# A change to a kernel

A Trainium2 kernel in Tile for eight cores. Each change is traced through the code before it is run; then its result is given, and at the end why.

## The inputs

From the reference program:

~~~python
kernel_name = 'mk_adaln_d1_jaxref_r4_c38039'
~~~

The reference program's inputs, by name, type and shape, before any split over the cores:

~~~text
L0_attn_x: bfloat16 [8, 1024, 256]
L0_attn_W_in: bfloat16 [768, 256]
L0_attn_W_out: bfloat16 [256, 256]
L0_ffn_routing_W: bfloat16 [8, 256]
L0_ffn_expert_bias: bfloat16 [8]
L0_ffn_sW1: bfloat16 [256, 128]
L0_ffn_sb1: bfloat16 [128]
L0_ffn_sW2: bfloat16 [128, 256]
L0_ffn_sb2: bfloat16 [256]
L0_ffn_rW1: bfloat16 [8, 256, 128]
L0_ffn_rb1: bfloat16 [8, 128]
L0_ffn_rW2: bfloat16 [8, 128, 256]
L0_ffn_rb2: bfloat16 [8, 256]
L0_c: bfloat16 [8, 256]
L0_wmod: bfloat16 [256, 1536]
~~~

## The kernel

This version passes the check below. Parts that the changes do not touch are left out, as marked.

~~~python
import einops
import numpy as np
import concourse.tile as tile
from concourse import mybir
from concourse.kernels.custom_comms.operand import get_peer_info
from concourse.libnrt import PhysicalAddress
from concourse.replica_groups import logical_to_physical_core_id
F32 = mybir.dt.float32
BF = mybir.dt.bfloat16
F16 = mybir.dt.float16
A = mybir.AluOpType
AF = mybir.ActivationFunctionType
AX = mybir.AxisListType
ET = mybir.EngineType
CORES = ("core_a", "core_b", "hbm")
P = 128
def input_shard_spec():
    return {"L0_attn_x": (CORES, None, None), "L0_c": (CORES, None)}
def _root(arm):
    rank = arm.logical % 8
    root = logical_to_physical_core_id(arm.logical - rank, arm.node_id_4)
    return rank, get_peer_info(arm.pa, PhysicalAddress.from_phys(root % 128, node_id=arm.node_id_4))
def _kappa():
    j = np.arange(6, dtype=np.float32)
    alpha = (j + 1.0) ** (-1.5)
    tail = np.flip(np.cumsum(np.flip(alpha)))
    beta = np.concatenate([np.zeros(1, np.float32), tail[1:]])
    beta = (beta / beta.sum()).astype(np.float64)
    return [float(v) for v in (4 * beta[2], 4 * beta[4], beta[1], 16 * beta[3], beta[5])]
TABLES = {"s": "silu_and_others", "e": "natural_log_exp_and_others"}
class View:
    def __init__(self, lt, idx, chain):
        self.lt, self.idx, self.chain = lt, idx, chain
    def _n(self, f, c):
        return View(self.lt, f(self.idx), self.chain + [c])
    def __getitem__(self, k):
        return self._n(lambda a: a[k], lambda ap: ap[k])
    def rearrange(self, p, **kw):
        return self._n(lambda a: einops.rearrange(a, p, **kw), lambda ap: ap.rearrange(p, **kw))
    def unsqueeze(self, d):
        return self._n(lambda a: np.expand_dims(a, d), lambda ap: ap.unsqueeze(d))
    def to_broadcast(self, s):
        return self._n(lambda a: np.broadcast_to(a, s), lambda ap: ap.to_broadcast(s))
    @property
    def free(self):
        return int(np.prod(self.idx.shape[1:]))
    def span(self):
        i = self.idx
        return int(i.min()), int(i.max())
    def ap(self):
        r = self.lt.base
        for c in self.chain:
            r = c(r)
        return r
class LT:
    def __init__(self, tag, shape, dtype, name):
        self.tag, self.shape, self.dtype, self.name = tag, shape, dtype, name
        self.uses, self.log, self.base, self.slot = [], [], None, None
        n = int(np.prod(shape[1:]))
        self.n = n
        self.bank = 512 if dtype == F32 else 1024
        self.full = np.broadcast_to(np.arange(n, dtype=np.int32).reshape([1] + list(shape[1:])), shape)
    def __getitem__(self, k):
        return View(self, self.full, [])[k]
class Op:
    __slots__ = ("eng", "fn", "cost", "prio", "deps", "lts", "idx", "lat", "start", "end", "ndep", "succ", "tab", "name", "stage", "cols")
class Sched:
    LAT = 0.17
    def __init__(self):
        self.ops, self.tags, self.lts, self.base_prio, self.step = [], {}, [], 0.0, 0.0
        self.lt_psum = set()
    def tag(self, name, pool, bufs, n, dtype, psum=False):
        self.tags[name] = dict(pool=pool, bufs=bufs, n=n, dtype=dtype, psum=psum, tiles=[])
    def tile(self, tag, shape, dtype, name=None, pool=None):
        if tag not in self.tags:
            self.tag(tag, pool, 1, int(np.prod(shape[1:])), dtype)
        lt = LT(tag, list(shape), dtype, name or tag)
        self.lts.append(lt)
        return lt
    stage = None
    def at(self, prio, step=0.01, stage=None):
        self.stage = stage or prio
        self.base_prio, self.step = prio, step
    def add(self, eng, fn, cost, reads, writes, lat=None, name=None):
        o = Op()
        o.eng, o.fn, o.cost, o.lat = eng, fn, cost, self.LAT if lat is None else lat
        o.tab = None
        o.name, o.stage = name, self.stage
        o.prio = self.base_prio
        self.base_prio += self.step
        o.idx = len(self.ops)
        deps, lts = {}, []
        for v, w in [(v, False) for v in reads] + [(v, True) for v in writes]:
            lo, hi = v.span()
            for j, l2, h2, w2 in v.lt.log:
                if (w or w2) and lo <= h2 and l2 <= hi and j != o.idx:
                    deps[j] = deps.get(j, False) or w2
                elif w and w2 and eng == "PE" and self.ops[j].eng == "PE" and lo // v.lt.bank == l2 // v.lt.bank:
                    deps[j] = True
            if v.lt not in lts:
                lts.append(v.lt)
        for v, w in [(v, False) for v in reads] + [(v, True) for v in writes]:
            lo, hi = v.span()
            v.lt.log.append((o.idx, lo, hi, w))
        for t in lts:
            t.uses.append(o.idx)
        o.deps, o.lts = deps, lts
        self.ops.append(o)
        return o
    TICK = 3.413
    FILL = 1e9
    SWITCH = 0.5
    def count(self, t, cols):
        k = int(t / self.TICK)
        self.ticks[k] = self.ticks.get(k, 0) + cols
        self.cols.append((t, cols))
    def window(self, t):
        return sum(c for u, c in self.cols[-60:] if u > t - self.TICK)
    def pe_time(self, t, cols):
        warm = self.ticks.get(int(t / self.TICK) - 1, 0) >= 3060
        return cols / (1950.0 if warm else 1200.0)
    def schedule(self):
# ... lines 123 to 139 left out
        left = len(ops)
# ... lines 141 to 146 left out
        def head(n):
            q = queue[n]
            while q[0].slot is not None:
                q.pop(0)
            return q[0]
# ... lines 152 to 228 left out
        self.order = order
        self.span = max(o.end for o in order if isinstance(o, Op))
        self.nfill = sum(o is None for o in order)
        return self.span
    def emit(self):
        for n, t in self.tags.items():
            for k in range(t["bufs"]):
                t["tiles"].append(t["pool"].tile([P, t["n"]], t["dtype"], name=f"{n}_{k}"))
        for t in self.lts:
            if t.slot is None:
                continue
            g = self.tags[t.tag]
            b = g["tiles"][t.slot][:]
            if t.dtype != g["dtype"]:
                b = b.bitcast(t.dtype)
            b = b[0 : t.shape[0], 0 : t.n]
            if len(t.shape) > 2:
                names = "abcdef"[: len(t.shape) - 1]
                b = b.rearrange("p (" + " ".join(names) + ") -> p " + " ".join(names), **{c: s for c, s in zip(names, t.shape[1:])})
            t.base = b
        for o in self.order:
            if isinstance(o, str):
                self.load_table(TABLES[o])
            else:
                (o.fn if o else self.filler)()
class Eng:
    def __init__(self, sched, key, obj):
        self._s, self._k, self._o = sched, key, obj
# ... lines 257 to 264 left out
            def fn():
                a = [x.ap() if isinstance(x, View) else x for x in args]
                k = {n: (x.ap() if isinstance(x, View) else x) for n, x in kw.items()}
                getattr(obj, m)(*a, **k)
# ... lines 269 to 274 left out
def _cost(k, m, args, kw, out, reads, sch):
    ps = lambda v: isinstance(v, View) and sch.tags[v.lt.tag]["psum"]
# ... lines 277 to 282 left out
        mv = args[2] if m == "matmul" else args[1]
# ... lines 284 to 293 left out
    if k == "DVE":
        if m == "reciprocal":
            r = 6.3
        elif m in ("scalar_tensor_tensor", "tensor_reduce", "bn_stats", "max", "bn_aggr"):
# ... lines 298 to 300 left out
        elif m in ("tensor_tensor", "tensor_sub"):
# ... lines 302 to 304 left out
        return (r * n + 70) / 1e3, None
    if kw.get("op") == A.pow:
        return 0.35 + 0.16 * n, None
    r = {"tensor_tensor": 2.07 if allbf else 2.24, "tensor_scalar": 3.5, "tensor_copy": 0.95, "memset": 0.95}.get(m, 2.2)
    return (r * n + 70) / 1e3, None
OFF = {"PER": 16.83, "S0": -162.71, "S1": -73.42, "S2": -61.49, "S3": -5.09, "A10": -351.1, "A11": -184.15, "A12": -94.87, "A13": -93.61, "A20": -46.88, "A21": -22.49, "A22": 0.45, "A23": 25.49, "A30": -67.51, "A31": 52.99, "A32": 60.95, "A33": 99.25, "F10": -1.77, "F11": 58.84, "F12": 109.15, "F13": 99.64, "F20": -23.42, "F21": 79.8, "F22": 60.09, "F23": 100.05}
MODE = {"Pv": "DAGGG", "Sm": "HDHDH", "hn": "D"}
def build(ins, outs, nc, consts, send):
    R = Sched()
    R.EPS = 0.05
    sb, ps = "sb", "ps"
    kap = _kappa()
    clip = float(np.float32(1.0 - 1e-6))
    V, S, G, T = (Eng(R, k, o) for k, o in (("DVE", nc.vector), ("ACT", nc.scalar), ("Pool", nc.gpsimd), ("PE", nc.tensor)))
    D = Eng(R, "SP", nc.sync)
    DA = Eng(R, "ACT", nc.scalar)
# ... lines 321 to 324 left out
    def w(name, shape, dtype):
        return R.tile(name, shape, dtype, pool=sb)
    def psum(shape, dtype, name, tag="p"):
        return R.tile(tag, shape, dtype, name)
    def many(tag, bufs, shape, dtype):
        R.tag(tag, sb, bufs, int(np.prod(shape[1:])), dtype)
    x = w("x", [P, 8, 256], BF)
# ... lines 332 to 340 left out
    w1 = w("w1", [P, 2, 9, P], BF)
    w2 = w("w2", [P, 9, 256], BF)
# ... lines 343 to 364 left out
    D.dma_start(w2[:, 0:8, :], ins["L0_ffn_rW2"][:, :, :].rearrange("e h d -> h e d"))
    D.dma_start(w2[:, 8, :], ins["L0_ffn_sW2"][:, :])
    D.dma_start(x[:, 4:8, :], xsrc[:, 4:8, :])
    idb = cst[:, 2, :]
    half = w("half", [P, 2], F32)
    V.memset(half[:, 0:1], -0.5)
    V.memset(half[:, 1:2], 0.5)
    bm1 = w("bm1", [P, 4], F32)
    for n, v in enumerate((-1.0, -2.5, -0.75, -0.5)):
        V.memset(bm1[:, n : n + 1], v)
    brow = w("brow", [P, 768], F16)
    onesb = w("onesb", [P, P], F16)
    G.memset(onesb[:], 0.0)
    G.memset(onesb[0:3, :], 1.0)
    G.memset(onesb[32:35, :], 1.0)
    G.memset(brow[:], 0.0)
    SA = w("SA", [P, 10, 5, 32], F32)
    G.memset(SA[:, 0:2, :, :], 0.0)
    ones = w("ones", [P, P], F32)
    V.memset(ones[:], 1.0)
    KAP2 = w("KAP2", [P, 2, 5, 16], F32)
    for b in range(5):
        G.memset(KAP2[:, :, b, :], kap[b])
    onesq = ones
    I32 = w("I32", [P, P], F32)
    U32 = w("U32", [P, P], F32)
    L32 = w("L32", [P, P], F32)
    V.tensor_copy(I32[:], idb)
    def split3(dst, src, tmp):
        V.tensor_copy(dst[0], src)
        V.tensor_sub(tmp, src, dst[0])
        V.tensor_copy(dst[1], tmp)
        V.tensor_sub(tmp, tmp, dst[1])
        V.tensor_copy(dst[2], tmp)
# ... lines 399 to 405 left out
    def mods(m0, m1):
        mp = psum([P, 10, 3], F32, "mp")
        for m in range(m0, m1):
            for t in range(2):
                for k in range(2):
                    T.matmul(mp[:, 2 * m + t, :], wmod[:, k, m * 256 + t * P : m * 256 + t * P + P], sc3[:, :, k], start=(k == 0), stop=(k == 1))
        V.tensor_reduce(modc[:, 2 * m0 : 2 * m1], mp[:, 2 * m0 : 2 * m1, :], axis=AX.X, op=A.add)
    mods(0, 2)
    V.tensor_scalar(ca1, ca1, 1.0, None, op0=A.add)
    WT = w("WT", [P, 2, 768], BF)
# ... lines 416 to 436 left out
    CB = [R.tile(f"C{b}", [P, 512], F32) for b in range(3)]
# ... lines 438 to 447 left out
    V.tensor_scalar(cb1, cb1, 1.0, None, op0=A.add)
    def gate(dst, src, n, wd):
        a, s = w(f"ga_{n}", [P, wd], F32), w(f"gs_{n}", [P, wd], F32)
        S.activation(a[:], src, AF.Abs)
        V.tensor_scalar(a[:], a[:], 0.25, None, op0=A.max)
        V.tensor_scalar(s[:], src, 0.0, 2.0, op0=A.is_ge, op1=A.mult)
        V.scalar_tensor_tensor(dst, s[:], -1.0, a[:], op0=A.add, op1=A.mult)
# ... lines 455 to 481 left out
    def split2(dst, src):
        V.tensor_copy(dst[:, :, 0, :], src)
        V.tensor_tensor(tmp16[:], src, dst[:, :, 0, :], op=A.subtract)
        V.tensor_copy(dst[:, :, 1, :], tmp16[:])
# ... lines 486 to 522 left out
    b1 = w("b1", [P, 9], F32)
# ... lines 524 to 526 left out
    G.memset(b2g[:], 0.0)
    V.tensor_tensor(b2g[0:9, :], b2n[:], gbb[0:9, :], op=A.mult)
    sel = w("sel", [P, 8, P], BF)
    for e in range(8):
        G.tensor_copy(sel[:, e, :], cst[:, 2, e : e + 1].to_broadcast([P, P]))
    w2g = w("w2g", [P, 9, 256], BF)
    for e in (8, 0, 1, 2, 3, 4, 5, 6, 7):
        G.tensor_tensor(w2g[:, e, :], w2[:, e, :], gbb[:], op=A.mult)
    xT = w("xT", [P, 2, 1024], BF)
    oT = w("oT", [P, 2, 1024], BF)
    Cs = [CB[b // 2][:, (b % 2) * 256 : (b % 2) * 256 + 256] for b in range(5)]
    Cd = CB[2][:, 256:416]
    many("st", 2, [P, 2, 6], F32)
    many("mv", 2, [P, 2, 2], F32)
    many("rr", 2, [P, 2], F32)
    many("nm", 2, [P, 2], F32)
    many("Kb", 2, [P, 512], BF)
    many("hn", 2, [P, 512], F32)
    many("hi", 2, [P, 512], F16)
    many("lo", 2, [P, 512], F16)
    many("B", 2, [P, 5120], F32)
    many("Z", 1, [P, 1024], F32)
    many("um", 1, [P, 1024], F32)
    many("vb", 2, [P, 512], BF)
    many("Pv", 3, [P, 2560], BF)
    many("H", 3, [P, 512], F32)
    many("Sq", 2, [P, 160], F32)
    many("Qp", 2, [P, 2560], BF)
    many("dn", 2, [P, 160], F32)
    many("rd", 2, [P, 32], F32)
    many("o", 2, [P, 512], BF)
    many("r2", 2, [P, 2], F32)
    many("nm2", 2, [P, 2], F32)
# ... lines 560 to 564 left out
    for q in cfxs:
        G.memset(q[:], 0.0)
        G.memset(q[:, :, 8:9], 1.0)
    many("cfT", 2, [P, 256], BF)
    many("hd", 5, [P, 512], BF)
    many("mine", 2, [P, 512], BF)
    st8 = {}
    def stats(src, st, mv, t):
        V.bn_stats(st[:, t, :], src)
        V.bn_aggr(mv[:, t, :], st[:, t, :])
    def rsqrt(dst_, var, n):
        V.tensor_scalar(dst_, var, 1e-5, None, op0=A.add)
        G.tensor_tensor(dst_, dst_, half[:, 0:1].to_broadcast([P, n]), op=A.pow)
    fl = dict(skip_group_check=True)
    def A1(i):
        d = st8.setdefault(i, {})
        st = R.tile("st", [P, 2, 6], F32)
        mv = R.tile("mv", [P, 2, 2], F32)
        rr = R.tile("rr", [P, 2], F32)
        hn = R.tile("hn", [P, 2, 256], F32)
        hi = R.tile("hi", [P, 2, 256], F16)
        lo = R.tile("lo", [P, 2, 256], F16)
        for t in range(2):
            stats(x[:, 2 * i + t, :], st, mv, t)
        rsqrt(rr[:], mv[:, :, 1], 2)
        if MODE["hn"] == "A":
            nm = R.tile("nm", [P, 2], F32)
            V.scalar_tensor_tensor(nm[:], mv[:, :, 0], -1.0, rr[:], op0=A.mult, op1=A.mult)
        for t in range(2):
            if MODE["hn"] == "A":
                S.activation(hn[:, t, :], x[:, 2 * i + t, :], AF.Identity, scale=rr[:, t : t + 1], bias=nm[:, t : t + 1])
            else:
                V.tensor_scalar(hn[:, t, :], x[:, 2 * i + t, :], mv[:, t, 0:1], rr[:, t : t + 1], op0=A.subtract, op1=A.mult)
        hT = psum([P, 2, 256], F32, "hT")
        for t in range(2):
            for k in range(2):
                T.transpose(hT[:, k, t * P : (t + 1) * P], hn[:, t, k * P : (k + 1) * P], I32[:])
        for k in range(2):
            S.activation(hi[:, k, :], hT[:, k, :], AF.Copy, scale=ca1[:, k : k + 1])
            V.scalar_tensor_tensor(lo[:, k, :], hT[:, k, :], ca1[:, k : k + 1], hi[:, k, :], op0=A.mult, op1=A.subtract)
        d.update(hi=hi, lo=lo)
    def A2(i):
        d = st8[i]
        hi, lo = d["hi"], d["lo"]
        B = R.tile("B", [P, 5, 2, 512], F32)
        Z = R.tile("Z", [P, 2, 512], F32)
        um = R.tile("um", [P, 2, 512], F32)
        vb = R.tile("vb", [P, 2, 256], BF)
        for t in range(2):
            ts = slice(t * P, (t + 1) * P)
            qk = psum([P, 512], F32, "qk")
            T.matmul(qk[:], onesb[:], brow[:, 0:512], start=True, stop=False)
            for k in range(2):
                T.matmul(qk[:], hi[:, k, ts], WT[:, k, 0:512], start=False, stop=False)
                T.matmul(qk[:], lo[:, k, ts], WT[:, k, 0:512], start=False, stop=(k == 1))
            V.tensor_scalar(B[:, 2, t, :], qk[:], clip, -clip, op0=A.min, op1=A.max)
            S.activation(B[:, 0, t, :], B[:, 2, t, :], AF.Square)
        vp = psum([P, 2, 256], F32, "vp")
        for t in range(2):
            ts = slice(t * P, (t + 1) * P)
            T.matmul(vp[:, t, :], onesb[:], brow[:, 512:768], start=True, stop=False)
            for k in range(2):
                T.matmul(vp[:, t, :], hi[:, k, ts], WT[:, k, 512:768], start=False, stop=(k == 1))
        S.copy(vb[:], vp[:])
        S.activation(um[:], B[:, 0, :, :], AF.Identity, bias=bm1[:, 2:3])
        S.activation(Z[:], B[:, 0, :, :], AF.Square, scale=4.0, bias=bm1[:, 1:2])
        S.activation(B[:, 1, :, :], B[:, 0, :, :], AF.Square, scale=2.0, bias=bm1[:, 0:1])
        G.tensor_tensor(B[:, 3, :, :], um[:], B[:, 2, :, :], op=A.mult)
        V.scalar_tensor_tensor(B[:, 4, :, :], Z[:], -1.25, B[:, 2, :, :], op0=A.add, op1=A.mult)
        Pv = R.tile("Pv", [P, 5, 2, 256], BF)
        sl = slice(2 + 2 * i, 4 + 2 * i)
        for b in (2, 0, 1, 3, 4):
            if MODE["Pv"][b] == "A":
                Kb = R.tile("Kb", [P, 2, 256], BF)
                if b < 2:
                    S.activation(Kb[:], B[:, b, :, 256:512], AF.Identity, bias=bm1[:, 3:4])
                else:
                    S.copy(Kb[:], B[:, b, :, 256:512])
                V.tensor_tensor(Pv[:, b, :, :], Kb[:], vb[:], op=A.mult)
            elif b < 2:
                V.scalar_tensor_tensor(Pv[:, b, :, :], B[:, b, :, 256:512], -0.5, vb[:], op0=A.add, op1=A.mult)
            else:
                (G if MODE["Pv"][b] == "G" else V).tensor_tensor(Pv[:, b, :, :], B[:, b, :, 256:512], vb[:], op=A.mult)
            B4 = B[:, b, :, :].rearrange("p t (h d) -> p (t h) d", d=16)
            if MODE["Sm"][b] == "H":
                H = R.tile("H", [P, 64, 8], F32)
                G.tensor_tensor(H[:], B4[:, :, 0:8], B4[:, :, 8:16], op=A.add)
                V.tensor_reduce(SA[:, sl, b, :], H[:].rearrange("p (t h) d -> p t h d", t=2), axis=AX.X, op=A.add)
            else:
                V.tensor_reduce(SA[:, sl, b, :], B[:, b, :, :].rearrange("p t (h d) -> p t h d", d=16), axis=AX.X, op=A.add)
            if b < 2:
                V.tensor_scalar(SA[:, sl, b, :], SA[:, sl, b, :], -8.0, None, op0=A.add)
        Sq = R.tile("Sq", [P, 2, 5, 16], F32)
        G.tensor_tensor(Sq[:], SA[:, sl, :, 0:16], KAP2[:], op=A.mult)
        d.update(B=B, Pv=Pv, Sq=Sq)
    def XT(i):
        xp = psum([P, 2, 256], BF, "xTp")
        for k in range(2):
            for t in range(2):
                T.transpose(xp[:, k, t * P : (t + 1) * P], x[:, 2 * i + t, k * P : (k + 1) * P], idb)
        S.copy(xT[:, :, i * 256 : i * 256 + 256], xp[:])
    def A3(i):
        d = st8[i]
        B, Pv, Sq = d["B"], d["Pv"], d["Sq"]
        Qp = R.tile("Qp", [P, 2, 5, 256], BF)
        Sks = lambda a: SA[:, a : a + 2, :, 16:32]
        for t in range(2):
            j = 2 * i + t
            prev = (lambda b: Pv[:, b, 0, :]) if t else (lambda b: st8[i - 1]["Pv"][:, b, 1, :])
            for b in range(5):
                if j:
                    T.matmul(Cs[b], C16[:, b, 1, :], prev(b), start=False, stop=False, **fl)
                T.matmul(Cs[b], C16[:, b, 0, :], Pv[:, b, t, :], start=(j == 0 and b % 2 == 0), stop=True, **fl)
            V.scalar_tensor_tensor(Qp[:, t, 0:2, :], B[:, 0:2, t, 0:256], -0.5, CB[0][:].rearrange("p (b d) -> p b d", b=2), op0=A.add, op1=A.mult)
            V.tensor_tensor(Qp[:, t, 2:4, :], B[:, 2:4, t, 0:256], CB[1][:].rearrange("p (b d) -> p b d", b=2), op=A.mult)
            V.tensor_tensor(Qp[:, t, 4, :], B[:, 4, t, 0:256], Cs[4], op=A.mult)
        if i:
            T.matmul(Cd, L32[:], Sks(2 * i), start=False, stop=False, **fl)
        T.matmul(Cd, onesq[:], Sks(2 * i + 1), start=False, stop=False, **fl)
        T.matmul(Cd, U32[:], Sks(2 * i + 2), start=False, stop=True, **fl)
        dn = R.tile("dn", [P, 2, 5, 16], F32)
        V.tensor_tensor(dn[:], Sq[:], Cd.rearrange("p (t b h) -> p t b h", t=2, h=16), op=A.mult)
        rd = R.tile("rd", [P, 2, 16], F32)
        V.tensor_reduce(rd[:], dn[:].rearrange("p t b h -> p t h b"), axis=AX.X, op=A.add)
        V.tensor_scalar(rd[:], rd[:], 1e-7, None, op0=A.add)
        V.reciprocal(rd[:], rd[:])
        npm = psum([P, 2, 256], F32, "npm")
        for t in range(2):
            for b in range(5):
                T.matmul(npm[:, t, :], idb, Qp[:, t, b, :], start=(b == 0), stop=(b == 4))
        o = R.tile("o", [P, 2, 256], BF)
        V.tensor_tensor(o[:].rearrange("p t (h d) -> p (t h) d", d=16), npm[:].rearrange("p t (h d) -> p (t h) d", d=16), rd[:].rearrange("p t h -> p (t h)").unsqueeze(2).to_broadcast([P, 32, 16]), op=A.mult)
        op = psum([P, 2, 256], BF, "op")
        for c in range(2):
            for t in range(2):
                T.transpose(op[:, c, t * P : (t + 1) * P], o[:, t, c * P : (c + 1) * P], idb)
        S.copy(oT[:, :, i * 256 : i * 256 + 256], op[:])
    def F1(i):
        d = st8[i]
        y = psum([P, 2, 256], F32, "y", tag="y")
        T.matmul(y[:].rearrange("p t d -> p (t d)"), idb, x[:, 2 * i : 2 * i + 2, :].rearrange("p t d -> p (t d)"), start=True, stop=False, **fl)
        for t in range(2):
            gs = slice((2 * i + t) * P, (2 * i + t + 1) * P)
            for c in range(2):
                T.matmul(y[:, t, :], oT[:, c, gs], WoT[:, c, :], start=False, stop=(c == 1), **fl)
        st2 = R.tile("st", [P, 2, 6], F32)
        mv2 = R.tile("mv", [P, 2, 2], F32)
        r2 = R.tile("r2", [P, 2], F32)
        nm2 = R.tile("nm2", [P, 2], F32)
        h2 = R.tile("h2", [P, 2, 256], BF)
        h2T = R.tile("h2T", [P, 2, 256], BF)
        lg = R.tile("sm", [P, 2, 8], F32, "lg")
        ab = R.tile("sm", [P, 2, 8], F32, "ab")
        cf = R.tile("sm", [P, 2, 8], F32, "cf")
        mx = R.tile("mx", [P, 2, 8], F32, "mx")
        cfx = cfxs[i % 2]
        for t in range(2):
            stats(y[:, t, :], st2, mv2, t)
        rsqrt(r2[:], mv2[:, :, 1], 2)
        V.scalar_tensor_tensor(nm2[:], mv2[:, :, 0], -1.0, r2[:], op0=A.mult, op1=A.mult)
        for t in range(2):
            S.activation(h2[:, t, :], y[:, t, :], AF.Identity, scale=r2[:, t : t + 1], bias=nm2[:, t : t + 1])
        lgp = psum([P, 2, 8], F32, "lgp")
        for t in range(2):
            gs = slice((2 * i + t) * P, (2 * i + t + 1) * P)
            n = 0
            for m, Rr in ((xT, R1), (oT, R2)):
                for k in range(2):
                    for s in range(2):
                        T.matmul(lgp[:, t, :], m[:, k, gs], Rr[:, k, s, :], start=(n == 0), stop=(n == 7))
                        n += 1
        for t in range(2):
            V.scalar_tensor_tensor(lg[:, t, :], lgp[:, t, :], r2[:, t : t + 1], cst8[:], op0=A.mult, op1=A.add)
        def softplus_tail():
            a, l = ab[:].ap(), lg[:].ap()
            nc.scalar.activation(a, l, AF.Abs)
            nc.scalar.activation(a, a, AF.Exp, scale=-1.0)
            nc.scalar.activation(a, a, AF.Ln, bias=1.0)
        R.add("ACT", softplus_tail, 0.5, [lg[:]], [ab[:]]).tab = "e"
        V.scalar_tensor_tensor(cf[:], lg[:], 1e-35, ab[:], op0=A.max, op1=A.add)
        def sqrt_tail():
            c = cf[:].ap()
            nc.scalar.activation(c, c, AF.Ln)
            nc.scalar.activation(c, c, AF.Exp, scale=0.5)
        R.add("ACT", sqrt_tail, 0.35, [cf[:]], [cf[:]]).tab = "e"
        for t in range(2):
            V.max(mx[:, t, :], lg[:, t, :])
            V.scalar_tensor_tensor(cfx[:, t, 0:8], lg[:, t, :], mx[:, t, 1:2], cf[:, t, :], op0=A.is_ge, op1=A.mult)
        hq = psum([P, 2, 256], BF, "hq")
        for k in range(2):
            for t in range(2):
                T.transpose(hq[:, k, t * P : (t + 1) * P], h2[:, t, k * P : (k + 1) * P], idb)
        for k in range(2):
            S.activation(h2T[:, k, :], hq[:, k, :], AF.Identity, scale=cb1[:, k : k + 1], bias=sbc[:, k : k + 1])
        cfT = R.tile("cfT", [P, 256], BF)
        ctp = psum([P, 256], BF, "ctp")
        for t in range(2):
            T.transpose(ctp[:, t * P : (t + 1) * P], cfx[:, t, :], idb)
        S.copy(cfT[:], ctp[:])
        d.update(h2T=h2T, cfT=cfT, y=y)
    def F2(i):
        d = st8[i]
        h2T, cfT, y = d["h2T"], d["cfT"], d["y"]
        for e0 in (8, 0, 2, 4, 6):
            es = [8] if e0 == 8 else [e0, e0 + 1]
            hpp = psum([P, 2, 256], F32, "hpp")
            hd = R.tile("hd", [P, 2, 256], BF)
            for n, e in enumerate(es):
                for k in range(2):
                    T.matmul(hpp[:, n, :], w1[:, k, e, :], h2T[:, k, :], start=(k == 0), stop=(k == 1))
            for n, e in enumerate(es):
                S.activation(hd[:, n, :], hpp[:, n, :], AF.Silu, bias=b1[:, e : e + 1]).tab = "s"
            if e0 < 8:
                cbp = psum([P, 2, 256], F32, "cbp")
                for n, e in enumerate(es):
                    T.matmul(cbp[:, n, :], sel[:, e, :], cfT[:], start=True, stop=True)
                V.tensor_tensor(hd[:], hd[:], cbp[:], op=A.mult)
            for n, e, t in [(n, e, t) for n, e in enumerate(es) for t in range(2)] if e0 != 6 or i < 3 else [(0, 6, 0), (1, 7, 0), (0, 6, 1), (1, 7, 1)]:
                    T.matmul(y[:, t, :], hd[:, n, t * P : (t + 1) * P], w2g[:, e, :], start=False, stop=(e == 7), **fl)
            if e0 == 8:
                for t in range(2):
                    T.matmul(y[:, t, :], cfT[:, t * P : (t + 1) * P], b2g[:], start=False, stop=False, **fl)
        mine = R.tile("mine", [P, 2, 256], BF)
        if i < 3:
            S.copy(mine[:], y[:])
            R.add("Pool", lambda: send(2 * i, 2, mine[:].ap()), 0.5, [mine[:]], [])
        else:
            for t in range(2):
                S.copy(mine[:, t, :], y[:, t, :])
                R.add("Pool", lambda t=t: send(2 * i + t, 1, mine[:, t : t + 1, :].ap()), 0.5, [mine[:, t : t + 1, :]], [])
    def filler():
        nc.tensor.matmul(CB[2][:, 416:512].ap(), zz[:].ap(), zz[:, 0:96].ap(), start=False, stop=True, skip_group_check=True)
    R.load_table = nc.scalar.preload_act_table_set
    R.filler, R.fill_from = filler, fill_ready
    for i in range(4):
        b = i * OFF["PER"]
        R.at(b + OFF[f"A1{i}"], stage=f"A1{i}")
        A1(i)
        R.at(b + OFF[f"A2{i}"], stage=f"A2{i}")
        A2(i)
        XT(i)
        R.at(b + OFF[f"A3{i}"], stage=f"A3{i}")
# ... lines 807 to 812 left out
def kernel(tc: tile.TileContext, ins: dict, outs: list) -> None:
    nc = tc.nc
    upper = np.triu(np.ones((P, P)))
    c = np.concatenate([upper, 1.0 - upper, np.eye(P)], axis=1)
    consts = nc.inline_tensor(c.astype(mybir.dt.np(BF)), name="tri")
    dst = outs[0][:, :, :].rearrange("r (j p) d -> p r j d", p=P)
    with tc.sbuf_pool(name="sb", bufs=1) as sb, tc.psum_pool(name="ps", bufs=1) as ps:
        every = sb.tile([P, 7, 8, 256], BF, name="every")
        with tc.collective(replica_groups=[list(range(8))], shared_outs=[every[:]], sems=5) as cc:
            first = [0]
            def send(j0, n, mine):
                c = first[0]
                first[0] += 1
                for arm in tc.SwitchCoreId([ET.Pool, ET.SP], n=256):
                    rank, pi = _root(arm)
                    if rank:
                        cc.remote_dma(every[:, rank - 1, j0 : j0 + n, :], mine, remote_sem=cc.sems[c], pid=pi.peer_pid, routing_id=pi.peer_routing_id, dma_engine_mask=pi.peer_dma_mask)
                    else:
                        if c == 0:
                            cc.wait_entry_barrier(synchronizes=[])
                        nc.sync.dma_start(out=dst[:, 0, j0 : j0 + n, :], in_=mine)
                        cc.wait_inc(cc.sems[c], 3 * 16 + 4 * 8, acquire=[every[:, :, j0 : j0 + n, :]])
                        for j in range(j0, j0 + n):
                            nc.sync.dma_start(out=dst[:, 1:8, j, :], in_=every[:, :, j, :])
            R = build(ins, outs, nc, consts, send)
            for t in R.tags.values():
                t["pool"] = ps if t["psum"] else sb
            R.schedule()
            with tc.manual_schedule():
                R.emit()
~~~

## The check

Each version is built for the chip and then run in the instruction-level simulator with its race detector on. The run must end, and the outputs must be finite and agree with the reference within bounds. A version can fail by a data race, a semaphore race, a deadlock, NaN or inf, wrong values, a read of memory that it has not written, or a refusal by the build. The simulator fills memory that was never written with NaN and refuses most reads of bytes that still belong to an earlier tile. Tile gives a tile its slot at its first write; tiles of one tag take their slots in the order in which the code first writes them, while other ready work may be reordered; a deadlock over slots is found when the kernel is built.

## Change 1, to the kernel above

~~~diff
--- before.py
+++ after.py
@@ -1,5 +1,6 @@
 import einops
 import numpy as np
+import concourse.bass as bass
 import concourse.tile as tile
 from concourse import mybir
 from concourse.kernels.custom_comms.operand import get_peer_info
@@ -233,7 +234,7 @@
     def emit(self):
         for n, t in self.tags.items():
             for k in range(t["bufs"]):
-                t["tiles"].append(t["pool"].tile([P, t["n"]], t["dtype"], name=f"{n}_{k}"))
+                t["tiles"].append(t["pool"].tile([t.get("parts", P), t["n"]], t["dtype"], name=f"{n}_{k}"))
         for t in self.lts:
             if t.slot is None:
                 continue
@@ -307,8 +308,12 @@
         return 0.35 + 0.16 * n, None
     r = {"tensor_tensor": 2.07 if allbf else 2.24, "tensor_scalar": 3.5, "tensor_copy": 0.95, "memset": 0.95}.get(m, 2.2)
     return (r * n + 70) / 1e3, None
-OFF = {"PER": 16.83, "S0": -162.71, "S1": -73.42, "S2": -61.49, "S3": -5.09, "A10": -351.1, "A11": -184.15, "A12": -94.87, "A13": -93.61, "A20": -46.88, "A21": -22.49, "A22": 0.45, "A23": 25.49, "A30": -67.51, "A31": 52.99, "A32": 60.95, "A33": 99.25, "F10": -1.77, "F11": 58.84, "F12": 109.15, "F13": 99.64, "F20": -23.42, "F21": 79.8, "F22": 60.09, "F23": 100.05}
-MODE = {"Pv": "DAGGG", "Sm": "HDHDH", "hn": "D"}
+UNITS = [1, 2, 2, 2, 1]
+OFF = {"PER": 10.0, "S0": -62.71, "S1": -13.42, "S2": 8.0, "S3": 12.0}
+for _s, _v in {"A1": -2.0, "A2": 2.96, "A3": 11.77, "F1": 17.9, "F2": 26.78}.items():
+    for _i in range(len(UNITS)):
+        OFF[f"{_s}{_i}"] = _v
+MODE = {"Pv": "DAGGG" * len(UNITS), "Sm": "HDHDH" * len(UNITS), "hn": "D" * len(UNITS), "T5": "D" * len(UNITS), "clip": "D" * len(UNITS), "cf": "M" * (len(UNITS) - 1) + "P"}
 def build(ins, outs, nc, consts, send):
     R = Sched()
     R.EPS = 0.05
@@ -369,8 +374,8 @@
     half = w("half", [P, 2], F32)
     V.memset(half[:, 0:1], -0.5)
     V.memset(half[:, 1:2], 0.5)
-    bm1 = w("bm1", [P, 4], F32)
-    for n, v in enumerate((-1.0, -2.5, -0.75, -0.5)):
+    bm1 = w("bm1", [P, 5], F32)
+    for n, v in enumerate((-1.0, -2.5, -0.75, -0.5, -1.25)):
         V.memset(bm1[:, n : n + 1], v)
     brow = w("brow", [P, 768], F16)
     onesb = w("onesb", [P, P], F16)
@@ -566,37 +571,40 @@
         G.memset(q[:], 0.0)
         G.memset(q[:, :, 8:9], 1.0)
     many("cfT", 2, [P, 256], BF)
+    many("cfb", 2, [P, 2048], BF)
     many("hd", 5, [P, 512], BF)
     many("mine", 2, [P, 512], BF)
     st8 = {}
+    J0 = [sum(UNITS[:i]) for i in range(len(UNITS))]
     def stats(src, st, mv, t):
         V.bn_stats(st[:, t, :], src)
         V.bn_aggr(mv[:, t, :], st[:, t, :])
     def rsqrt(dst_, var, n):
-        V.tensor_scalar(dst_, var, 1e-5, None, op0=A.add)
+        G.tensor_scalar(dst_, var, 1e-5, None, op0=A.add)
         G.tensor_tensor(dst_, dst_, half[:, 0:1].to_broadcast([P, n]), op=A.pow)
     fl = dict(skip_group_check=True)
     def A1(i):
         d = st8.setdefault(i, {})
-        st = R.tile("st", [P, 2, 6], F32)
-        mv = R.tile("mv", [P, 2, 2], F32)
-        rr = R.tile("rr", [P, 2], F32)
-        hn = R.tile("hn", [P, 2, 256], F32)
-        hi = R.tile("hi", [P, 2, 256], F16)
-        lo = R.tile("lo", [P, 2, 256], F16)
-        for t in range(2):
-            stats(x[:, 2 * i + t, :], st, mv, t)
-        rsqrt(rr[:], mv[:, :, 1], 2)
-        if MODE["hn"] == "A":
-            nm = R.tile("nm", [P, 2], F32)
+        n, j0 = UNITS[i], J0[i]
+        st = R.tile("st", [P, n, 6], F32)
+        mv = R.tile("mv", [P, n, 2], F32)
+        rr = R.tile("rr", [P, n], F32)
+        hn = R.tile("hn", [P, n, 256], F32)
+        hi = R.tile("hi", [P, 2, n * P], F16)
+        lo = R.tile("lo", [P, 2, n * P], F16)
+        for t in range(n):
+            stats(x[:, j0 + t, :], st, mv, t)
+        rsqrt(rr[:], mv[:, :, 1], n)
+        if MODE["hn"][i] == "A":
+            nm = R.tile("nm", [P, n], F32)
             V.scalar_tensor_tensor(nm[:], mv[:, :, 0], -1.0, rr[:], op0=A.mult, op1=A.mult)
-        for t in range(2):
-            if MODE["hn"] == "A":
-                S.activation(hn[:, t, :], x[:, 2 * i + t, :], AF.Identity, scale=rr[:, t : t + 1], bias=nm[:, t : t + 1])
+        for t in range(n):
+            if MODE["hn"][i] == "A":
+                S.activation(hn[:, t, :], x[:, j0 + t, :], AF.Identity, scale=rr[:, t : t + 1], bias=nm[:, t : t + 1])
             else:
-                V.tensor_scalar(hn[:, t, :], x[:, 2 * i + t, :], mv[:, t, 0:1], rr[:, t : t + 1], op0=A.subtract, op1=A.mult)
-        hT = psum([P, 2, 256], F32, "hT")
-        for t in range(2):
+                V.tensor_scalar(hn[:, t, :], x[:, j0 + t, :], mv[:, t, 0:1], rr[:, t : t + 1], op0=A.subtract, op1=A.mult)
+        hT = psum([P, 2, n * P], F32, "hT")
+        for t in range(n):
             for k in range(2):
                 T.transpose(hT[:, k, t * P : (t + 1) * P], hn[:, t, k * P : (k + 1) * P], I32[:])
         for k in range(2):
@@ -605,22 +613,27 @@
         d.update(hi=hi, lo=lo)
     def A2(i):
         d = st8[i]
+        n, j0 = UNITS[i], J0[i]
         hi, lo = d["hi"], d["lo"]
-        B = R.tile("B", [P, 5, 2, 512], F32)
-        Z = R.tile("Z", [P, 2, 512], F32)
-        um = R.tile("um", [P, 2, 512], F32)
-        vb = R.tile("vb", [P, 2, 256], BF)
-        for t in range(2):
+        B = R.tile("B", [P, 5, n, 512], F32)
+        Z = R.tile("Z", [P, n, 512], F32)
+        um = R.tile("um", [P, n, 512], F32)
+        vb = R.tile("vb", [P, n, 256], BF)
+        for t in range(n):
             ts = slice(t * P, (t + 1) * P)
             qk = psum([P, 512], F32, "qk")
             T.matmul(qk[:], onesb[:], brow[:, 0:512], start=True, stop=False)
             for k in range(2):
                 T.matmul(qk[:], hi[:, k, ts], WT[:, k, 0:512], start=False, stop=False)
                 T.matmul(qk[:], lo[:, k, ts], WT[:, k, 0:512], start=False, stop=(k == 1))
-            V.tensor_scalar(B[:, 2, t, :], qk[:], clip, -clip, op0=A.min, op1=A.max)
+            if MODE["clip"][i] == "A":
+                S.copy(B[:, 2, t, :], qk[:])
+                V.tensor_scalar(B[:, 2, t, :], B[:, 2, t, :], clip, -clip, op0=A.min, op1=A.max)
+            else:
+                V.tensor_scalar(B[:, 2, t, :], qk[:], clip, -clip, op0=A.min, op1=A.max)
             S.activation(B[:, 0, t, :], B[:, 2, t, :], AF.Square)
-        vp = psum([P, 2, 256], F32, "vp")
-        for t in range(2):
+        vp = psum([P, n, 256], F32, "vp")
+        for t in range(n):
             ts = slice(t * P, (t + 1) * P)
             T.matmul(vp[:, t, :], onesb[:], brow[:, 512:768], start=True, stop=False)
             for k in range(2):
@@ -630,12 +643,16 @@
         S.activation(Z[:], B[:, 0, :, :], AF.Square, scale=4.0, bias=bm1[:, 1:2])
         S.activation(B[:, 1, :, :], B[:, 0, :, :], AF.Square, scale=2.0, bias=bm1[:, 0:1])
         G.tensor_tensor(B[:, 3, :, :], um[:], B[:, 2, :, :], op=A.mult)
-        V.scalar_tensor_tensor(B[:, 4, :, :], Z[:], -1.25, B[:, 2, :, :], op0=A.add, op1=A.mult)
-        Pv = R.tile("Pv", [P, 5, 2, 256], BF)
-        sl = slice(2 + 2 * i, 4 + 2 * i)
+        if MODE["T5"][i] == "G":
+            S.activation(Z[:], Z[:], AF.Identity, bias=bm1[:, 4:5])
+            G.tensor_tensor(B[:, 4, :, :], Z[:], B[:, 2, :, :], op=A.mult)
+        else:
+            V.scalar_tensor_tensor(B[:, 4, :, :], Z[:], -1.25, B[:, 2, :, :], op0=A.add, op1=A.mult)
+        Pv = R.tile("Pv", [P, 5, n, 256], BF)
+        sl = slice(2 + j0, 2 + j0 + n)
         for b in (2, 0, 1, 3, 4):
-            if MODE["Pv"][b] == "A":
-                Kb = R.tile("Kb", [P, 2, 256], BF)
+            if MODE["Pv"][5 * i + b] == "A":
+                Kb = R.tile("Kb", [P, n, 256], BF)
                 if b < 2:
                     S.activation(Kb[:], B[:, b, :, 256:512], AF.Identity, bias=bm1[:, 3:4])
                 else:
@@ -644,33 +661,35 @@
             elif b < 2:
                 V.scalar_tensor_tensor(Pv[:, b, :, :], B[:, b, :, 256:512], -0.5, vb[:], op0=A.add, op1=A.mult)
             else:
-                (G if MODE["Pv"][b] == "G" else V).tensor_tensor(Pv[:, b, :, :], B[:, b, :, 256:512], vb[:], op=A.mult)
+                (G if MODE["Pv"][5 * i + b] == "G" else V).tensor_tensor(Pv[:, b, :, :], B[:, b, :, 256:512], vb[:], op=A.mult)
             B4 = B[:, b, :, :].rearrange("p t (h d) -> p (t h) d", d=16)
-            if MODE["Sm"][b] == "H":
-                H = R.tile("H", [P, 64, 8], F32)
+            if MODE["Sm"][5 * i + b] == "H":
+                H = R.tile("H", [P, 32 * n, 8], F32)
                 G.tensor_tensor(H[:], B4[:, :, 0:8], B4[:, :, 8:16], op=A.add)
-                V.tensor_reduce(SA[:, sl, b, :], H[:].rearrange("p (t h) d -> p t h d", t=2), axis=AX.X, op=A.add)
+                V.tensor_reduce(SA[:, sl, b, :], H[:].rearrange("p (t h) d -> p t h d", t=n), axis=AX.X, op=A.add)
             else:
                 V.tensor_reduce(SA[:, sl, b, :], B[:, b, :, :].rearrange("p t (h d) -> p t h d", d=16), axis=AX.X, op=A.add)
             if b < 2:
-                V.tensor_scalar(SA[:, sl, b, :], SA[:, sl, b, :], -8.0, None, op0=A.add)
-        Sq = R.tile("Sq", [P, 2, 5, 16], F32)
-        G.tensor_tensor(Sq[:], SA[:, sl, :, 0:16], KAP2[:], op=A.mult)
+                G.tensor_scalar(SA[:, sl, b, :], SA[:, sl, b, :], -8.0, None, op0=A.add)
+        Sq = R.tile("Sq", [P, n, 5, 16], F32)
+        G.tensor_tensor(Sq[:], SA[:, sl, :, 0:16], KAP2[:, 0:n, :, :], op=A.mult)
         d.update(B=B, Pv=Pv, Sq=Sq)
     def XT(i):
-        xp = psum([P, 2, 256], BF, "xTp")
+        n, j0 = UNITS[i], J0[i]
+        xp = psum([P, 2, n * P], BF, "xTp")
         for k in range(2):
-            for t in range(2):
-                T.transpose(xp[:, k, t * P : (t + 1) * P], x[:, 2 * i + t, k * P : (k + 1) * P], idb)
-        S.copy(xT[:, :, i * 256 : i * 256 + 256], xp[:])
+            for t in range(n):
+                T.transpose(xp[:, k, t * P : (t + 1) * P], x[:, j0 + t, k * P : (k + 1) * P], idb)
+        S.copy(xT[:, :, j0 * P : (j0 + n) * P], xp[:])
     def A3(i):
         d = st8[i]
+        n, j0 = UNITS[i], J0[i]
         B, Pv, Sq = d["B"], d["Pv"], d["Sq"]
-        Qp = R.tile("Qp", [P, 2, 5, 256], BF)
-        Sks = lambda a: SA[:, a : a + 2, :, 16:32]
-        for t in range(2):
-            j = 2 * i + t
-            prev = (lambda b: Pv[:, b, 0, :]) if t else (lambda b: st8[i - 1]["Pv"][:, b, 1, :])
+        Qp = R.tile("Qp", [P, n, 5, 256], BF)
+        Sks = lambda a: SA[:, a : a + n, :, 16:32]
+        for t in range(n):
+            j = j0 + t
+            prev = (lambda b: Pv[:, b, 0, :]) if t else (lambda b: st8[i - 1]["Pv"][:, b, UNITS[i - 1] - 1, :])
             for b in range(5):
                 if j:
                     T.matmul(Cs[b], C16[:, b, 1, :], prev(b), start=False, stop=False, **fl)
@@ -678,62 +697,65 @@
             V.scalar_tensor_tensor(Qp[:, t, 0:2, :], B[:, 0:2, t, 0:256], -0.5, CB[0][:].rearrange("p (b d) -> p b d", b=2), op0=A.add, op1=A.mult)
             V.tensor_tensor(Qp[:, t, 2:4, :], B[:, 2:4, t, 0:256], CB[1][:].rearrange("p (b d) -> p b d", b=2), op=A.mult)
             V.tensor_tensor(Qp[:, t, 4, :], B[:, 4, t, 0:256], Cs[4], op=A.mult)
-        if i:
-            T.matmul(Cd, L32[:], Sks(2 * i), start=False, stop=False, **fl)
-        T.matmul(Cd, onesq[:], Sks(2 * i + 1), start=False, stop=False, **fl)
-        T.matmul(Cd, U32[:], Sks(2 * i + 2), start=False, stop=True, **fl)
-        dn = R.tile("dn", [P, 2, 5, 16], F32)
-        V.tensor_tensor(dn[:], Sq[:], Cd.rearrange("p (t b h) -> p t b h", t=2, h=16), op=A.mult)
-        rd = R.tile("rd", [P, 2, 16], F32)
+        g0 = (j0 + UNITS[0] % 2) % 2
+        cd = Cd[:, g0 * 80 : (g0 + n) * 80]
+        terms = [(L32, 0, -2), (ones, -1, -1), (U32, 0, 0)]
+        for k, (M, _, o_) in enumerate(terms):
+            if j0 + n - 1 + o_ >= 0:
+                T.matmul(cd, M[:], Sks(j0 + o_ + 2), start=False, stop=(k == 2), **fl)
+        dn = R.tile("dn", [P, n, 5, 16], F32)
+        V.tensor_tensor(dn[:], Sq[:], cd.rearrange("p (t b h) -> p t b h", t=n, h=16), op=A.mult)
+        rd = R.tile("rd", [P, n, 16], F32)
         V.tensor_reduce(rd[:], dn[:].rearrange("p t b h -> p t h b"), axis=AX.X, op=A.add)
         V.tensor_scalar(rd[:], rd[:], 1e-7, None, op0=A.add)
         V.reciprocal(rd[:], rd[:])
-        npm = psum([P, 2, 256], F32, "npm")
-        for t in range(2):
+        npm = psum([P, n, 256], F32, "npm")
+        for t in range(n):
             for b in range(5):
                 T.matmul(npm[:, t, :], idb, Qp[:, t, b, :], start=(b == 0), stop=(b == 4))
-        o = R.tile("o", [P, 2, 256], BF)
-        V.tensor_tensor(o[:].rearrange("p t (h d) -> p (t h) d", d=16), npm[:].rearrange("p t (h d) -> p (t h) d", d=16), rd[:].rearrange("p t h -> p (t h)").unsqueeze(2).to_broadcast([P, 32, 16]), op=A.mult)
-        op = psum([P, 2, 256], BF, "op")
+        o = R.tile("o", [P, n, 256], BF)
+        V.tensor_tensor(o[:].rearrange("p t (h d) -> p (t h) d", d=16), npm[:].rearrange("p t (h d) -> p (t h) d", d=16), rd[:].rearrange("p t h -> p (t h)").unsqueeze(2).to_broadcast([P, 16 * n, 16]), op=A.mult)
+        op = psum([P, 2, n * P], BF, "op")
         for c in range(2):
-            for t in range(2):
+            for t in range(n):
                 T.transpose(op[:, c, t * P : (t + 1) * P], o[:, t, c * P : (c + 1) * P], idb)
-        S.copy(oT[:, :, i * 256 : i * 256 + 256], op[:])
+        S.copy(oT[:, :, j0 * P : (j0 + n) * P], op[:])
     def F1(i):
         d = st8[i]
-        y = psum([P, 2, 256], F32, "y", tag="y")
-        T.matmul(y[:].rearrange("p t d -> p (t d)"), idb, x[:, 2 * i : 2 * i + 2, :].rearrange("p t d -> p (t d)"), start=True, stop=False, **fl)
-        for t in range(2):
-            gs = slice((2 * i + t) * P, (2 * i + t + 1) * P)
+        n, j0 = UNITS[i], J0[i]
+        y = psum([P, n, 256], F32, "y", tag="y")
+        T.matmul(y[:].rearrange("p t d -> p (t d)"), idb, x[:, j0 : j0 + n, :].rearrange("p t d -> p (t d)"), start=True, stop=False, **fl)
+        for t in range(n):
+            gs = slice((j0 + t) * P, (j0 + t + 1) * P)
             for c in range(2):
                 T.matmul(y[:, t, :], oT[:, c, gs], WoT[:, c, :], start=False, stop=(c == 1), **fl)
-        st2 = R.tile("st", [P, 2, 6], F32)
-        mv2 = R.tile("mv", [P, 2, 2], F32)
-        r2 = R.tile("r2", [P, 2], F32)
-        nm2 = R.tile("nm2", [P, 2], F32)
-        h2 = R.tile("h2", [P, 2, 256], BF)
-        h2T = R.tile("h2T", [P, 2, 256], BF)
-        lg = R.tile("sm", [P, 2, 8], F32, "lg")
-        ab = R.tile("sm", [P, 2, 8], F32, "ab")
-        cf = R.tile("sm", [P, 2, 8], F32, "cf")
-        mx = R.tile("mx", [P, 2, 8], F32, "mx")
+        st2 = R.tile("st", [P, n, 6], F32)
+        mv2 = R.tile("mv", [P, n, 2], F32)
+        r2 = R.tile("r2", [P, n], F32)
+        nm2 = R.tile("nm2", [P, n], F32)
+        h2 = R.tile("h2", [P, n, 256], BF)
+        h2T = R.tile("h2T", [P, 2, n * P], BF)
+        lg = R.tile("sm", [P, n, 8], F32, "lg")
+        ab = R.tile("sm", [P, n, 8], F32, "ab")
+        cf = R.tile("sm", [P, n, 8], F32, "cf")
+        mx = R.tile("mx", [P, n, 8], F32, "mx")
         cfx = cfxs[i % 2]
-        for t in range(2):
+        for t in range(n):
             stats(y[:, t, :], st2, mv2, t)
-        rsqrt(r2[:], mv2[:, :, 1], 2)
+        rsqrt(r2[:], mv2[:, :, 1], n)
         V.scalar_tensor_tensor(nm2[:], mv2[:, :, 0], -1.0, r2[:], op0=A.mult, op1=A.mult)
-        for t in range(2):
+        for t in range(n):
             S.activation(h2[:, t, :], y[:, t, :], AF.Identity, scale=r2[:, t : t + 1], bias=nm2[:, t : t + 1])
-        lgp = psum([P, 2, 8], F32, "lgp")
-        for t in range(2):
-            gs = slice((2 * i + t) * P, (2 * i + t + 1) * P)
-            n = 0
+        lgp = psum([P, n, 8], F32, "lgp")
+        for t in range(n):
+            gs = slice((j0 + t) * P, (j0 + t + 1) * P)
+            c = 0
             for m, Rr in ((xT, R1), (oT, R2)):
                 for k in range(2):
                     for s in range(2):
-                        T.matmul(lgp[:, t, :], m[:, k, gs], Rr[:, k, s, :], start=(n == 0), stop=(n == 7))
-                        n += 1
-        for t in range(2):
+                        T.matmul(lgp[:, t, :], m[:, k, gs], Rr[:, k, s, :], start=(c == 0), stop=(c == 7))
+                        c += 1
+        for t in range(n):
             V.scalar_tensor_tensor(lg[:, t, :], lgp[:, t, :], r2[:, t : t + 1], cst8[:], op0=A.mult, op1=A.add)
         def softplus_tail():
             a, l = ab[:].ap(), lg[:].ap()
@@ -747,56 +769,61 @@
             nc.scalar.activation(c, c, AF.Ln)
             nc.scalar.activation(c, c, AF.Exp, scale=0.5)
         R.add("ACT", sqrt_tail, 0.35, [cf[:]], [cf[:]]).tab = "e"
-        for t in range(2):
+        for t in range(n):
             V.max(mx[:, t, :], lg[:, t, :])
             V.scalar_tensor_tensor(cfx[:, t, 0:8], lg[:, t, :], mx[:, t, 1:2], cf[:, t, :], op0=A.is_ge, op1=A.mult)
-        hq = psum([P, 2, 256], BF, "hq")
+        hq = psum([P, 2, n * P], BF, "hq")
         for k in range(2):
-            for t in range(2):
+            for t in range(n):
                 T.transpose(hq[:, k, t * P : (t + 1) * P], h2[:, t, k * P : (k + 1) * P], idb)
         for k in range(2):
             S.activation(h2T[:, k, :], hq[:, k, :], AF.Identity, scale=cb1[:, k : k + 1], bias=sbc[:, k : k + 1])
-        cfT = R.tile("cfT", [P, 256], BF)
-        ctp = psum([P, 256], BF, "ctp")
-        for t in range(2):
+        cfT = R.tile("cfT", [P, n * P], BF)
+        ctp = psum([P, n * P], BF, "ctp")
+        for t in range(n):
             T.transpose(ctp[:, t * P : (t + 1) * P], cfx[:, t, :], idb)
         S.copy(cfT[:], ctp[:])
+        if MODE["cf"][i] == "M":
+            dcf = R.tile(f"dcf{i}", [8, n * P], BF, pool="dr")
+            R.tags[f"dcf{i}"]["parts"] = 8
+            cfb = R.tile("cfb", [P, 8, n * P], BF)
+            D.dma_start(dcf[:], cfT[0:8, :])
+            D.dma_start(cfb[:], dcf[:].unsqueeze(0).to_broadcast([P, 8, n * P]))
+            d["cfb"] = cfb
         d.update(h2T=h2T, cfT=cfT, y=y)
     def F2(i):
         d = st8[i]
-        h2T, cfT, y = d["h2T"], d["cfT"], d["y"]
+        n, j0 = UNITS[i], J0[i]
+        h2T, cfT, y, cfb = d["h2T"], d["cfT"], d["y"], d.get("cfb")
         for e0 in (8, 0, 2, 4, 6):
             es = [8] if e0 == 8 else [e0, e0 + 1]
-            hpp = psum([P, 2, 256], F32, "hpp")
-            hd = R.tile("hd", [P, 2, 256], BF)
-            for n, e in enumerate(es):
+            hpp = psum([P, 2, n * P], F32, "hpp")
+            hd = R.tile("hd", [P, 2, n * P], BF)
+            for m, e in enumerate(es):
                 for k in range(2):
-                    T.matmul(hpp[:, n, :], w1[:, k, e, :], h2T[:, k, :], start=(k == 0), stop=(k == 1))
-            for n, e in enumerate(es):
-                S.activation(hd[:, n, :], hpp[:, n, :], AF.Silu, bias=b1[:, e : e + 1]).tab = "s"
-            if e0 < 8:
-                cbp = psum([P, 2, 256], F32, "cbp")
-                for n, e in enumerate(es):
-                    T.matmul(cbp[:, n, :], sel[:, e, :], cfT[:], start=True, stop=True)
+                    T.matmul(hpp[:, m, :], w1[:, k, e, :], h2T[:, k, :], start=(k == 0), stop=(k == 1))
+            for m, e in enumerate(es):
+                S.activation(hd[:, m, :], hpp[:, m, :], AF.Silu, bias=b1[:, e : e + 1]).tab = "s"
+            if e0 < 8 and MODE["cf"][i] == "M":
+                V.tensor_tensor(hd[:], hd[:], cfb[:, e0 : e0 + 2, :], op=A.mult)
+            elif e0 < 8:
+                cbp = psum([P, 2, n * P], F32, "cbp")
+                for m, e in enumerate(es):
+                    T.matmul(cbp[:, m, :], sel[:, e, :], cfT[:], start=True, stop=True)
                 V.tensor_tensor(hd[:], hd[:], cbp[:], op=A.mult)
-            for n, e, t in [(n, e, t) for n, e in enumerate(es) for t in range(2)] if e0 != 6 or i < 3 else [(0, 6, 0), (1, 7, 0), (0, 6, 1), (1, 7, 1)]:
-                    T.matmul(y[:, t, :], hd[:, n, t * P : (t + 1) * P], w2g[:, e, :], start=False, stop=(e == 7), **fl)
+            for m, e, t in [(m, e, t) for t in range(n) for m, e in enumerate(es)]:
+                T.matmul(y[:, t, :], hd[:, m, t * P : (t + 1) * P], w2g[:, e, :], start=False, stop=(e == 7), **fl)
             if e0 == 8:
-                for t in range(2):
+                for t in range(n):
                     T.matmul(y[:, t, :], cfT[:, t * P : (t + 1) * P], b2g[:], start=False, stop=False, **fl)
-        mine = R.tile("mine", [P, 2, 256], BF)
-        if i < 3:
-            S.copy(mine[:], y[:])
-            R.add("Pool", lambda: send(2 * i, 2, mine[:].ap()), 0.5, [mine[:]], [])
-        else:
-            for t in range(2):
-                S.copy(mine[:, t, :], y[:, t, :])
-                R.add("Pool", lambda t=t: send(2 * i + t, 1, mine[:, t : t + 1, :].ap()), 0.5, [mine[:, t : t + 1, :]], [])
+        mine = R.tile("mine", [P, n, 256], BF)
+        S.copy(mine[:], y[:])
+        R.add("Pool", lambda: send(j0, n, mine[:].ap()), 0.5, [mine[:]], [])
     def filler():
         nc.tensor.matmul(CB[2][:, 416:512].ap(), zz[:].ap(), zz[:, 0:96].ap(), start=False, stop=True, skip_group_check=True)
     R.load_table = nc.scalar.preload_act_table_set
     R.filler, R.fill_from = filler, fill_ready
-    for i in range(4):
+    for i in range(len(UNITS)):
         b = i * OFF["PER"]
         R.at(b + OFF[f"A1{i}"], stage=f"A1{i}")
         A1(i)
@@ -816,7 +843,7 @@
     c = np.concatenate([upper, 1.0 - upper, np.eye(P)], axis=1)
     consts = nc.inline_tensor(c.astype(mybir.dt.np(BF)), name="tri")
     dst = outs[0][:, :, :].rearrange("r (j p) d -> p r j d", p=P)
-    with tc.sbuf_pool(name="sb", bufs=1) as sb, tc.psum_pool(name="ps", bufs=1) as ps:
+    with tc.sbuf_pool(name="sb", bufs=1) as sb, tc.psum_pool(name="ps", bufs=1) as ps, tc.tile_pool(name="dr", bufs=1, space=bass.MemoryType.DRAM) as dr:
         every = sb.tile([P, 7, 8, 256], BF, name="every")
         with tc.collective(replica_groups=[list(range(8))], shared_outs=[every[:]], sems=5) as cc:
             first = [0]
@@ -836,7 +863,7 @@
                             nc.sync.dma_start(out=dst[:, 1:8, j, :], in_=every[:, :, j, :])
             R = build(ins, outs, nc, consts, send)
             for t in R.tags.values():
-                t["pool"] = ps if t["psum"] else sb
+                t["pool"] = ps if t["psum"] else dr if t["pool"] == "dr" else sb
             R.schedule()
             with tc.manual_schedule():
                 R.emit()
~~~

### Trace

1. Hunks in order.
   - `import bass`. `emit` uses `t.get("parts", P)` as the partition count.
   - `UNITS = [1,2,2,2,1]`, new `OFF` and per-unit `MODE` strings. `bm1` grows to 5 columns. Tag `cfb` is added, 2 x [P,2048] BF.
   - `rsqrt` moves its add to Pool, as does the -8 on `SA`.
   - A1, A2, XT, A3, F1 and F2 take `n, j0` for 2 and `2*i`. The `Cd` columns and terms are rewritten.
   - F1 adds DRAM tile `dcf{i}` and two SP DMAs into `cfb`. F2 reads `cfb` instead of `cbp` in mode M, reorders the y matmuls, and sends once per unit.
   - A DRAM pool `dr` is opened and assigned.

2. Unit indices. `J0 = [0,1,3,5,7]`, so the units cover tiles 0; 1,2; 3,4; 5,6; 7. The `OFF` loop makes keys A10..F24, which the loop over `range(5)` needs. `MODE["Pv"][5 * i + b]` reaches 24 in a string of 25. The per-unit strings have 5 characters; `cf` is "MMMMP". `SA` rows `2+j0 .. 2+j0+n` end at 10 for unit 4, equal to its size. `xT` and `oT` end at 8*128 = 1024. Unit 2 reads x tiles 3 and 4, filled by two DMAs; `span()` covers both writes in the log, so both become dependencies. The indices hold.

3. Does `Cd` still hold the right prefix? SA row 2+j is tile j, and rows 0 and 1 are zeroed. `g0 = (j0 + 1) % 2` gives 1, 0, 0, 0, 0.
   - Unit 0: cd = Cd[:,80:160]. L32 tests 0-2 < 0 and ones tests 0-1 < 0, so both are skipped; U32 reads Sks(2) = tile 0.
   - Unit 1: cd = Cd[:,0:160]. L32 reads rows 1,2 (zero, tile 0); ones reads rows 2,3 (tiles 0,1); U32 reads rows 3,4 (tiles 1,2). Group 0 becomes ones·0 + U·1, the prefix for tile 1. Group 1 becomes U·0 + L·0 + ones·1 + U·2, the prefix for tile 2.
   - Unit 2: L on tiles 1,2, ones on 2,3, U on 3,4: groups hold 3 and 4.
   - Unit 4: cd = Cd[:,0:80], which held tile 5. It adds L·5, ones·6, U·7.
   Every case is the required sum.

4. Are the written bits right when unit 0 writes only half of `Cd`? The single start that A3 issues in bank CB[2] is `start=(j == 0 and b % 2 == 0)` at b=4, j=0. The scheduler's clause `lo // v.lt.bank == l2 // v.lt.bank` makes the later Cd matmul depend on it. The Trainium skill's PSUM page says first_mm clears bits over the whole bank, and a later write without it overwrites clear columns and adds to set ones. Columns 80:160 are overwritten in unit 0; in unit 1 columns 0:80 are overwritten and 80:160 accumulate. The filler touches only 416:512. Correct, and no later start hits that bank.

5. Cs carry. `prev` for t=0 is `st8[i-1]["Pv"][:, b, UNITS[i-1]-1, :]`: unit 1 takes index 0 of unit 0, unit 2 index 1, unit 4 index 1 of unit 3. These are tiles 0, 2, 6. `Pv` has 3 buffers and the read is logged. This closes.

6. Single-tile shapes. With n=1 `hT`, `hpp` and `op` are [P,2,128]; `y`, `vp` and `npm` are [P,1,256]; `H` is [P,32,8], matched by `t=n`; `dn` is [P,1,5,16] against 80 columns; the broadcast is [P,16,16] for 16 heads. `emit` cuts `b[0:P, 0:t.n]` of the 512-wide slot. All agree. Could a BF tile in the "p" tag overflow? 2*256 is within 1024.

7. Pool operands. `G.tensor_scalar(dst_, var, ...)` reads `mv` or `mv2`, tiles made by `R.tile` under SBUF tags, also in F1 where `y` itself is PSUM. The `SA` add is SBUF too. GpSimd touches no PSUM. The next Pool op `pow` uses the same partitions, so each Q7 core reads its own 16. The `SA` add follows a VectorE reduce and precedes Pool's `Sq`; each is logged as a read or write.

8. Names. Is `n` shadowed before the send lambda? F2's loops now use `m`, the lgp counter is `c`, and `sqrt_tail` has its own `c`. The lambda `send(j0, n, mine[:].ap())` sees its own call's values. Nothing is clobbered.

9. The DRAM bounce. `R.tile(f"dcf{i}", [8, n * P], BF, pool="dr")` creates a tag with one buffer; `parts` = 8 is set before `emit`, and the pool line maps "dr" to `dr`. Writer: `dma_start(dcf[:], cfT[0:8, :])`, rows 0..7 being the expert rows of the transposed `cfx`. Reader: `dcf[:].unsqueeze(0).to_broadcast([P, 8, n*P])`, a step-0 source on the DRAM side with 128 outermost. The DMA page warns that the second DMA can read stale data unless it waits on the first's semaphore, the same queue not sufficing. `dcf` is a pool tile, so Tile records the read-after-write and emits that wait. A repeated source is allowed; the destination names each element once. `cfb[:, e0:e0+2, :]` is [P,2,n*P], matching `hd`, and row e equals what `sel[:, e, :]` broadcast. Values agree. How `__getattr__` and `_cost` treat a View as DMA source is left out.

10. Can the new SP DMAs deadlock with the sends? On the root, SP sits in `cc.wait_inc(cc.sems[c], ...)` until seven peers have sent unit c, and its later `dcf` DMA waits behind. Peers' unit c runs on their own queues with `cc.remote_dma` and reads nothing the root produces afterwards. Every core emits the same dependency-respecting order. No cycle; only delay.

11. Sends. Five units give c = 0..4 with `sems=5`, as before (3 + 2). The target 3*16+4*8 = 80 served both n=2 and n=1 earlier, so it does not depend on n. Each `j0 : j0 + n` slice is disjoint and the five cover 0..7.

12. y order. For e0=6 the list is (6,t0),(7,t0),(6,t1),(7,t1); stop falls on e=7 for each t, and `start=True` occurs only in F1. Mode P in unit 4 keeps `cbp`. Fine.

13. Space. `cfb` adds 2*4096 = 8192 bytes, `bm1` 4. The printed tiles alone come to roughly 180 KiB with this, and the weights and small tiles left out cannot be summed, so a refusal stays open. DRAM tiles take no SBUF.

14. Forecast: no fault follows from the printed lines. The riskiest new access is the read of `dcf` right after its DMA write; it is closed by being a pool tile under Tile's tracking and by the scheduler's log order. The residual doubts are SBUF room and the unseen helper lines.

Verdict before the run: it passes the check (chance of passing: 75 in 100).

### Result

The version was refused by the build.

~~~text
ValueError: Not enough space for pool "sb" with 213.5 kb per partition, max_allocated=0 in MemoryType.SB. There was 207.8740234375 kb per partition left
Pool allocated at kernel.py:936
~~~

## Trying a fix

Pool `sb` asks for 213.5 kb per partition and 207.874 kb are left, so 5.626 kb too much; step 13 left this open. The new tag `many("cfb", 2, [P, 2048], BF)` costs 2 * 2048 * 2 bytes = 8 kb. `bm1` grows by only 4 bytes, and `dcf{i}` goes to the DRAM pool. Without `cfb` the pool would need about 205.5 kb and fit, so that line set the refusal off. A repair must free at least 5.626 kb. One `cfb` buffer frees 4 kb: F2(i), its last reader, stands at 26.78 + 10i, before F1(i+1), its next writer, at 27.9 + 10i. The remaining 1.626 kb can come from `H`, a scratch tile of 2 kb that Pool writes and one VectorE reduce reads: two buffers instead of three free 2 kb.

~~~diff
--- before.py
+++ after.py
@@ -555,5 +555,5 @@
     many("vb", 2, [P, 512], BF)
     many("Pv", 3, [P, 2560], BF)
-    many("H", 3, [P, 512], F32)
+    many("H", 2, [P, 512], F32)
     many("Sq", 2, [P, 160], F32)
     many("Qp", 2, [P, 2560], BF)
@@ -572,5 +572,5 @@
         G.memset(q[:, :, 8:9], 1.0)
     many("cfT", 2, [P, 256], BF)
-    many("cfb", 2, [P, 2048], BF)
+    many("cfb", 1, [P, 2048], BF)
     many("hd", 5, [P, 512], BF)
     many("mine", 2, [P, 512], BF)
~~~

The pool falls by 4 + 2 kb to 207.5 kb, below 207.874 kb. Each reuse now waits for the last reader of the one `cfb` or of the older `H`. Neither reader needs the next tile of its own tag, so no slot cycle follows from the printed lines. The left-out slot code is a small risk; a second fault hidden behind the refusal, in the DRAM bounce or the single-tile units, is the larger one. Chance of passing: 82 in 100.

The patched version passed the check.

The run confirms that the pool now fits and that the remaining order passes the check. It was not run on a chip. The patch cures the fault and keeps the DRAM bounce. It gives up the second `cfb` buffer and the third `H` buffer, with the overlap they allowed. Neither cut was tested alone. The places of F1 and F2 at 27.9 + 10i and 26.78 + 10i rest partly on the left-out lines that apply those offsets.

## Why change 1 failed

The rule that decides the case is in the message: all slots of one pool must fit together in the space left. `emit` creates every slot of every SBUF tag in the pool `sb`, so slot counts add up whether or not the tiles are in use at the same time. Before the change the same pool fitted, with roughly 2.4 kb to spare, because no `cfb` tag existed.

On a chip. The build refuses this version, so no program exists and nothing reaches a chip.

The trace in hindsight. Step 13 stopped short. It counted the 8192 bytes of `cfb` correctly, then said that the weights and small tiles left out "cannot be summed" and left the refusal open, while step 14 still forecast that no fault follows.

Its "roughly 180 KiB" for the printed tiles came with no list, but it is right. Adding the SBUF declarations whose sizes are printed gives about 181 KiB: `B` 40 KiB, `every` 28, `Pv` 15, `Qp` 10, `cfb` 8, `SA` 6.25, `H` 6, `w1`, `w2` and `w2g` 4.5 each, `Z` and `um` 4 each, and so on. The Trainium skill's SBUF page gives about 208 KiB usable, which leaves about 27 KiB, and the left-out blocks hold more tiles, about 32 KiB by the message's total. Such a total next to that limit made 8 KiB of growth the riskiest item. Step 14 did name SBUF room as a doubt, but called the `dcf` read the riskiest new access.

Step 10 also said that SP "sits in" `cc.wait_inc`. By default that call executes nothing and holds no engine. This core's later reads and writes of the acquired slice of `every`, here the DMAs that copy it out, wait for the count.

The patched version passed, so the DRAM bounce and the single-tile units, which the refusal had kept from running, hid no second fault that the check finds.

To carry over. When a change adds SBUF tiles or buffers, list the printed tiles that hold space at the same time, each in bytes times its buffers, against the roughly 208 KiB usable, and weigh the growth as a refusal risk even where some tiles are not shown.
